# A change to a kernel

A Trainium2 kernel in raw Bass. Each change is traced through the code before it is run; then its result is given, and at the end why.

## The inputs

From the reference program:

~~~python
kernel_name = 'mk_gnn_preln_d4_gnn_r8_6fb394'
~~~

The reference program's inputs, by name, type and shape:

~~~text
x: float32 [6250, 96]
src: int32 [200000]
dst: int32 [200000]
edge_attr_32: float32 [200000, 32]
L0_gnn_W1_l: float32 [96, 96]
L0_gnn_b1: float32 [96]
L0_gnn_W1_r: float32 [96, 96]
L0_gnn_W2_l: float32 [96, 96]
L0_gnn_b2: float32 [96]
L0_gnn_W2_r: float32 [96, 96]
L1_gnn_W_self: float32 [96, 96]
L1_gnn_W_neigh: float32 [96, 96]
L1_gnn_b: float32 [96]
L2_gnn_W1_msg: float32 [96, 96]
L2_gnn_W1_edge: float32 [32, 96]
L2_gnn_W1_root: float32 [96, 96]
L2_gnn_b1: float32 [96]
L2_gnn_W2_msg: float32 [96, 96]
L2_gnn_W2_edge: float32 [32, 96]
L2_gnn_W2_root: float32 [96, 96]
L2_gnn_b2: float32 [96]
L3_gnn_W1: float32 [96, 96]
L3_gnn_b1: float32 [96]
L3_gnn_W2: float32 [96, 96]
L3_gnn_b2: float32 [96]
L3_gnn_gn1_w: float32 [96]
L3_gnn_gn1_b: float32 [96]
L3_gnn_gn1_a: float32 [96]
L3_gnn_gn2_w: float32 [96]
L3_gnn_gn2_b: float32 [96]
L3_gnn_gn2_a: float32 [96]
~~~

## The kernel

This version passes the check below. Parts that the changes do not touch are left out, as marked.

~~~python
from contextlib import ExitStack
import concourse.bass as bass
from concourse import mybir
P = 128
N, E, D, DE = 6250, 200000, 96, 32
TILES = -(-N // P)
NPAD = TILES * P
GROUP = 7
GROUPS = TILES // GROUP
HALF = 16
STEP = 2 * HALF
STEPS = -(-E // (P * STEP))
SLOTS = STEPS * STEP
TAIL = E - (P - 1) * SLOTS
MAIN, REST = 112, 15
QUAD = P // DE
BIG = 3.4028235e38
PAD_NODE = 8191
SRC_BITS = 13
WIN = 8
WINDOWS = NPAD // WIN
ROW = 32
ROWS = P * SLOTS // ROW
WIN_TILES = 3
WIN_ROWS = WIN_TILES * P // ROW
WIN_GROUP = 112
WIN_GROUPS = WINDOWS // WIN_GROUP
WIN_BLOCKS = TILES // WIN_GROUPS
QUARTER = 4
HOT_ROWS = QUARTER * WIN_TILES
CELLS = WIN * TILES
MAX_COUNT = 16.0
A_BUFS = 4
PARTS = 3
EPS = 1e-5
WEIGHTS = ["L0_gnn_W1_l", "L0_gnn_W1_r", "L0_gnn_W2_l", "L0_gnn_W2_r", "L1_gnn_W_self",
           "L1_gnn_W_neigh", "L2_gnn_W1_msg", "L2_gnn_W1_root", "L2_gnn_W2_msg",
           "L2_gnn_W2_root", "L3_gnn_W1", "L3_gnn_W2"]
BIASES = {"L0_gnn_W1_l": "L0_gnn_b1", "L0_gnn_W2_l": "L0_gnn_b2", "L1_gnn_W_self": "L1_gnn_b",
          "L2_gnn_W1_root": "L2_gnn_b1", "L2_gnn_W2_root": "L2_gnn_b2",
          "L3_gnn_W1": "L3_gnn_b1", "L3_gnn_W2": "L3_gnn_b2"}
NORMS = ["L3_gnn_gn1_w", "L3_gnn_gn1_b", "L3_gnn_gn1_a", "L3_gnn_gn2_w", "L3_gnn_gn2_b",
         "L3_gnn_gn2_a"]
STAGES = [
    ("setup",),
    ("norm",),
    ("edges", "h", "sum", "mean"),
    ("project", [("agg", "L0_gnn_W1_l"), ("h", "L0_gnn_W1_r")], "relu", "h2"),
    ("edges", "h2", "sum", "mean"),
    ("project", [("agg", "L0_gnn_W2_l"), ("h2", "L0_gnn_W2_r")], "add", "x"),
    ("norm",),
    ("edges", "h", "sum", "mean"),
    ("project", [("h", "L1_gnn_W_self"), ("agg", "L1_gnn_W_neigh")], "add", "x"),
    ("norm",),
    ("project", [("h", "L2_gnn_W1_msg")], "copy", "agg"),
    ("edges", "agg", "max", "some"),
    ("project", [("h", "L2_gnn_W1_root")], "leaky", "h2"),
    ("project", [("h2", "L2_gnn_W2_msg")], "copy", "agg"),
    ("edges", "agg", "max", "some"),
    ("project", [("h2", "L2_gnn_W2_root")], "leaky_add", "x"),
    ("norm",),
    ("edges", "h", "sum", "some"),
    ("project", [("agg", "L3_gnn_W1")], "copy", "agg2"),
    ("graphnorm", 0, "h", "h2"),
    ("edges", "h2", "sum", "some"),
    ("project", [("agg", "L3_gnn_W2")], "copy", "agg2"),
    ("graphnorm", 1, "h2", "x"),
]
def numbered():
    seen = {}
    for i, s in enumerate(STAGES):
        yield i, seen.get(s[0], 0), s
        seen[s[0]] = seen.get(s[0], 0) + 1
PASSES = [s for s in STAGES if s[0] == "edges"]
LOADS = 2 + len(WEIGHTS) + len(BIASES) + 2 * QUAD + len(NORMS)
class Chain:
    def __init__(self, engine, sem):
        self.engine, self.sem, self.n, self.reg, self.per = engine, sem, 0, None, 0
    def __call__(self, ins):
        self.n += 1
        ins.then_inc(self.sem, 1)
        self.engine.wait_ge(self.sem, self.n if self.reg is None else self.reg * self.per + self.n)
    def enter(self, reg, per, first=0):
        self.reg, self.per, self.at, self.first = reg, per, self.n, first
        self.n -= first * per
    def leave(self, trips):
        assert self.n == self.at + self.per - self.first * self.per
        self.n, self.reg = self.at + self.per * trips, None
def place(k):
    how = PASSES[k][2]
    return how, sum(s[2] == how for s in PASSES[:k])
def build(nc, a, out):
    f32, bf16, i32, f8 = mybir.dt.float32, mybir.dt.bfloat16, mybir.dt.int32, mybir.dt.float8e4
    ALU = mybir.AluOpType
    ACT = mybir.ActivationFunctionType
    AX = mybir.AxisListType
    with ExitStack() as ctx:
        def sb(name, shape, dt=f32):
            return ctx.enter_context(nc.sbuf_tensor(name, shape, dt))
        def sem(name):
            return ctx.enter_context(nc.semaphore(name))
        table = nc.dram_tensor("table", (NPAD, D), f32, kind="Internal").ap()
        running = nc.dram_tensor("running", (P * SLOTS, D), f32, kind="Internal").ap()
        keys = nc.dram_tensor("keys", (ROWS, ROW), i32, kind="Internal").ap()
        sample_rows = nc.dram_tensor("sample_rows", (P, SLOTS // ROW), f32, kind="Internal").ap()
        starts = nc.dram_tensor("starts", (NPAD + 1,), f32, kind="Internal").ap()
        adjacency = nc.dram_tensor("adjacency", (TILES, P, TILES * P // 2), bf16, kind="Internal").ap()
        edge_tail = nc.dram_tensor("edge_tail", (SLOTS, DE), f32, kind="Internal").ap()
        x = sb("x_sb", [P, TILES, D])
        h = sb("h_sb", [P, TILES, D])
        h2 = sb("h2_sb", [P, TILES, D])
        agg = sb("agg_sb", [P, TILES, D])
        tmp = sb("tmp_sb", [P, TILES, D])
        node_tile = {"x": x, "h": h, "h2": h2, "agg": agg, "agg2": tmp}
# ... lines 115 to 119 left out
        EDGE_WORDS, BLOCK_WORDS = 2 * HALF * (2 * D + DE), TILES * P // 4
# ... lines 121 to 125 left out
        parts = edge_buf[:, 0:TILES * PARTS * D // 2].bitcast(bf16).rearrange("p (t k f) -> p t k f", k=PARTS, f=D)
# ... lines 127 to 134 left out
        ident = sb("ident", [P, P])
# ... lines 136 to 188 left out
        end_i = sb("end_i", [P, TILES], i32)
        some = sb("some", [P, TILES])
        mean_scale = sb("mean_scale", [P, TILES])
        stat = sb("stat", [P, 2, TILES])
        prev_i = sb("prev_i", [P, 1], i32)
        col = sb("col", [P, 8])
        first_i = sb("first_i", [P, 1], i32)
# ... lines 196 to 198 left out
        w_all = sb("w_all", [D + 1, len(WEIGHTS), D])
        w_edge = sb("w_edge", [P, 2, QUAD, D])
        norm_p = sb("norm_p", [P, len(NORMS), D])
        node_stage = sb("node_stage", [P, 2, GROUP, D])
        nodeT = sb("nodeT", [D + 1, 2, GROUP, P])
        g_sum = sb("g_sum", [P, D])
        g_a = sb("g_a", [P, D])
        g_b = sb("g_b", [P, D])
        g_c = sb("g_c", [P, D])
        ps = ctx.enter_context(nc.psum_tensor("ps", [P, 8, 512], f32))
        ps_nodeT = [ps[0:D, 2 * i:2 * i + 2, :].rearrange("p b (t n) -> p (b t) n", n=P)[:, 0:GROUP, :]
                    for i in range(2)]
        ps_out = ps[:, 4:6, :].rearrange("p b (t n) -> p (b t) n", n=P)[:, 0:GROUP, 0:D]
        ps_outw = ps[:, 4:6, :].rearrange("p b (t n) -> p (b t) n", n=P)
        ps_eaT = [ps[:, i, :].rearrange("p (q n) -> p q n", n=P) for i in range(2)]
        ps_edge = ps[:, 2:6, 0:QUAD * D]
        ps_dec = ps[:, 0:2 * WIN_TILES, CELLS:CELLS + WIN_GROUP].rearrange("p (v k) n -> p v k n", v=2)
        ps_cells = ps[:, :, 0:CELLS].rearrange("p (b w) c -> p b w c", b=2)
        ps_bad = ps[:, 7, 0:1]
        ps_firsts = ps[:, 6, 0:P]
        ps_lastT = ps[0:D, 7, 0:P]
        ps_carry = ps[:, 7, 128:128 + D]
# ... lines 221 to 238 left out
        drained = sem("drained")
        std_in = sem("std_in")
        std_out = sem("std_out")
        sum_in = sem("sum_in")
        sum_out = sem("sum_out")
        def edge_set(name, passes):
            return dict(
                steps=sem(f"{name}_steps"),
                table_stored=sem(f"{name}_table_stored"),
                idx_ready=[sem(f"{name}_idx_ready{i}") for i in range(2)],
                gathered=[[sem(f"{name}_gathered{n}_{i}") for i in range(2)] for n in range(passes)],
                scanned=[sem(f"{name}_scanned{i}") for i in range(2)],
                stored=[sem(f"{name}_stored{i}") for i in range(2)],
                lastT_ready=sem(f"{name}_lastT_ready"),
                chain_ready=sem(f"{name}_chain_ready"),
                carry_ready=sem(f"{name}_carry_ready"),
                row_gathered=sem(f"{name}_row_gathered"),
                row_fixed=sem(f"{name}_row_fixed"),
                row_stored=sem(f"{name}_row_stored"),
                agg_gathered=sem(f"{name}_agg_gathered"))
        sets = {"sum": edge_set("sum", 5), "max": edge_set("max", 2)}
        ea_loaded = [sem(f"ea_loaded{i}") for i in range(2)]
        ea_turned = [sem(f"ea_turned{i}") for i in range(2)]
        eaT_ready = [sem(f"eaT_ready{i}") for i in range(2)]
        edge_ready = [sem(f"edge_ready{i}") for i in range(2)]
        edge_used = sem("edge_used")
        keys_made = sem("keys_made")
        keys_stored = sem("keys_stored")
        firsts_wide = sem("firsts_wide")
        firsts_turned = sem("firsts_turned")
# ... lines 269 to 284 left out
        bad_summed = sem("bad_summed")
        ok_ready = sem("ok_ready")
        dense_steps = sem("dense_steps")
        parts_ready = sem("parts_ready")
        a_loaded = [sem(f"a_loaded{i}") for i in range(A_BUFS)]
        a_used = [sem(f"a_used{i}") for i in range(A_BUFS)]
        acc_used = sem("acc_used")
        out_stored = sem("out_stored")
        marks = sem("marks")
        EDGE_PARTS = [(0, MAIN), (MAIN, P - 1), (P - 1, P)]
        def by_tile(v):
            return v.rearrange("(t p) f -> p t f", p=P)
# ... lines 297 to 300 left out
        LAST = TILES - 1
        LAST_N = N - LAST * P
# ... lines 303 to 305 left out
            def load_edges(to, v, done):
                for p0, p1 in EDGE_PARTS:
                    part = v[p0 * SLOTS:min(p1 * SLOTS, E)]
                    w = part.shape[0] // (p1 - p0)
                    sp.dma_start(to[p0:p1, 0:w], part.rearrange("(p s) -> p s", s=w)).then_inc(done, 16)
            def store_running(r, hf, q, n):
                sp.wait_ge(q["scanned"][hf], r + STEPS * n + 2)
                sp.dma_start(running_rows[:, bass.ds(r * (STEP * D) + hf * HALF * D, HALF * D)],
                             run[:, hf, :, :].rearrange("p s f -> p (s f)")).then_inc(q["stored"][hf], 16)
            def load_attributes(r, hf):
                at = bass.ds(r * (STEP * DE) + hf * HALF * DE, HALF * DE)
                for p0, p1 in EDGE_PARTS:
                    v = a["edge_attr_32"][p0 * SLOTS:p1 * SLOTS, :] if p1 < P else edge_tail
                    sp.dma_start(ea[p0:p1, hf, :, :].rearrange("p s f -> p (s f)"),
                                 v.rearrange("(p s) f -> p (s f)", s=SLOTS)[:, at]).then_inc(ea_loaded[hf], 16)
# ... lines 321 to 347 left out
            def store_blocks(first, end):
                with sp.Fori(first, end) as g:
                    for i in range(WIN_BLOCKS):
                        sp.wait_ge(cells_copied, g * (4 * WIN_BLOCKS) + 4 * i + 4 + 2)
                        sp.sem_inc(marks, 1)
                        sp.dma_start(adjacency[bass.ds(g * WIN_BLOCKS + i, 1), :, :].rearrange("a p n -> (a p) n"),
                                     block_stage[:, i, :, :].rearrange("p t n -> p (t n)").bitcast(bf16)
                                     ).then_inc(block_stored, 16)
                        sp.wait_ge(block_stored, g * (16 * WIN_BLOCKS) + 16 * i + 16)
                        sp.sem_inc(stage_free, 1)
# ... lines 358 to 405 left out
        def _(pool):
# ... lines 407 to 415 left out
            def gather(to, frm, idx, done):
                pool.indirect_dma_start(to, None, frm, bass.IndirectOffsetOnAxis(ap=idx, axis=0)
                                        ).then_inc(done, 16)
# ... lines 419 to 437 left out
            def edge_pass(q, n):
                with pool.Fori(0, STEPS) as r:
                    for hf in range(2):
                        pool.wait_ge(q["table_stored"], 16 * (n + 1))
                        pool.wait_ge(q["idx_ready"][hf], r + (STEPS + 1) * n + 1)
                        pool.wait_ge(q["scanned"][hf], r + STEPS * n + 1)
                        pool.sem_inc(marks, 1)
                        for s in range(HALF):
                            gather(msg[:, hf, s, :], table, idx_stage[:, hf, s:s + 1], q["gathered"][n][hf])
                for hf in range(2):
                    pool.wait_ge(q["stored"][hf], 16 * STEPS * (n + 1) + 16)
                gather(fix_row[:, :], running, first_i[:, :], q["row_gathered"])
                pool.wait_ge(q["row_fixed"], n + 1)
                pool.indirect_dma_start(running, bass.IndirectOffsetOnAxis(ap=first_i[:, :], axis=0),
                                        fixed[:, :], None).then_inc(q["row_stored"], 16)
                pool.wait_ge(q["row_stored"], 16 * (n + 1))
                for t in range(TILES):
                    gather(agg[:, t, :], running, end_i[:, t:t + 1], q["agg_gathered"])
            pool.wait_ge(ok_ready, 1)
            dense = pool.value_load(ok_i[0:1, 0:1], min_val=0, max_val=1)
            for i, k, stage in numbered():
# ... lines 459 to 467 left out
        def _(act):
            for s in (lhs_ready, *eaT_ready):
                act.sem_inc(s, 1)
            act.sem_inc(cells_copied, 2)
            def copy_keys(g):
                act.wait_ge(dec_turned, g + 1)
                for v in range(2):
                    at = bass.ds(g * (WIN_GROUP // QUARTER), WIN_GROUP // QUARTER)
                    act.copy(colsT[:, v, at, :, :].rearrange("p q j w -> p j q w"),
                             ps_dec[:, v, :, :].rearrange("p j (q w) -> p j q w", w=QUARTER)
                             ).then_inc(colsT_ready, 1)
            def copy_blocks(g):
                for i in range(WIN_BLOCKS):
                    act.wait_ge(stage_free, g * WIN_BLOCKS + i + 1)
                    for c in range(4):
                        cells = ps_cells[:, c % 2, :, :]
                        act.wait_ge(cells_ready, g * (4 * WIN_BLOCKS) + 4 * i + c + 3)
                        act.activation(junk[:, c % 2, :].rearrange("p (w c) -> p w c", c=CELLS), cells, ACT.Relu,
                                       bias=neg_max[:, :],
                                       accum_out=over[:, bass.ds(g * (4 * WIN_BLOCKS) + 4 * i + c, 1)])
                        act.copy(block_stage[:, i, :, c * 32:(c + 1) * 32].rearrange("p t (w d) -> p w d t", d=WIN),
                                 cells.rearrange("p w (d t) -> p w d t", t=TILES), saturate=False
                                 ).then_inc(cells_copied, 1)
            copy_keys(0)
            with act.Fori(0, WIN_GROUPS - 1) as g:
                copy_keys(g + 1)
                copy_blocks(g)
            copy_blocks(WIN_GROUPS - 1)
            roots = 0
            for i, k, stage in numbered():
                act.wait_ge(stage_done, i)
                if stage[0] in ("norm", "graphnorm"):
                    roots += 1
                    v = stat[:, 1, :] if stage[0] == "norm" else g_b[:, :]
                    act.wait_ge(std_in, roots)
                    act.activation(v, v, ACT.Sqrt).then_inc(std_out, 1)
                elif stage[0] == "project":
                    n = len(stage[1])
                    with act.Fori(0, GROUPS) as r:
                        act.wait_ge(transposed, r + GROUPS * k + 1)
                        for j, (name, _) in enumerate(stage[1]):
                            last = act.copy(node_stage[:, j, :, :],
                                            node_tile[name][:, bass.ds(r * GROUP, GROUP), :])
                        last.then_inc(staged, 1)
                        act.wait_ge(transposed, r + GROUPS * k + 2)
                        act.wait_ge(projected, r + GROUPS * k + 1)
                        for j in range(n):
                            last = act.copy(nodeT[0:D, j, :, :], ps_nodeT[j])
                        last.then_inc(lhs_ready, 1)
                elif stage[0] == "edges" and stage[2] == "max":
                    m = place(k)[1]
                    with act.Fori(0, STEPS) as r:
                        for hf in range(2):
                            act.wait_ge(ea_turned[hf], r + STEPS * m + 1)
                            act.wait_ge(edge_ready[hf], r + STEPS * m + 1)
                            act.copy(eaT[:, hf, :, :], ps_eaT[hf]).then_inc(eaT_ready[hf], 1)
        @block.tensor
        def _(pe):
            for s in (transposed, projected, *edge_ready, *a_used):
                pe.sem_inc(s, 1)
# ... lines 528 to 530 left out
            pe.wait_ge(firsts_wide, 1)
            pe.transpose(ps_firsts, firsts[:, :], ident[:, :]).then_inc(firsts_turned, 1)
            pe.wait_ge(wide_ready, 1)
            pe.transpose(ps_lastT, wide[:, :], ident[:, :]).then_inc(wideT_ready, 1)
# ... lines 535 to 562 left out
            pe.wait_ge(bad_ready, 1)
            pe.matmul(ps_bad, ones[:, :], bad[:, 0:1], start=True, stop=True).then_inc(bad_summed, 1)
            pe.wait_ge(ok_ready, 1)
            dense = pe.value_load(ok_i[0:1, 0:1], min_val=0, max_val=1)
            def dense_pass(n):
                pe.wait_ge(parts_ready, n + 1)
                with pe.Fori(0, GROUPS) as r:
                    for b in range(GROUP):
                        buf = b % A_BUFS
                        uses = len(range(buf, GROUP, A_BUFS))
                        pe.wait_ge(a_loaded[buf], r * (16 * uses) + 16 * (uses * GROUPS * n + b // A_BUFS + 1))
                        pe.wait_ge(acc_used, r * GROUP + TILES * n + b + 1)
                        pe.sem_inc(marks, 1)
                        for t in range(TILES):
                            last = pe.matmul(ps[:, b, 0:PARTS * D], a_buf[:, buf, t, :],
                                             parts[:, t, :, :].rearrange("p k f -> p (k f)"),
                                             start=(t == 0), stop=(t == TILES - 1))
                        last.then_inc(a_used[buf], 1)
            def mend(q, n):
                pe.wait_ge(q["scanned"][1], STEPS * (n + 1) + 1)
                pe.transpose(ps_lastT, run[:, 1, HALF - 1, :], ident[:, :]).then_inc(q["lastT_ready"], 1)
                pe.wait_ge(q["chain_ready"], n + 1)
                pe.transpose(ps_carry, chainT[:, 0:P], ident[0:D, 0:D]).then_inc(q["carry_ready"], 1)
            sums = 0
            for i, k, stage in numbered():
# ... lines 588 to 609 left out
                elif stage[0] == "edges":
# ... lines 611 to 616 left out
                    else:
                        with pe.Fori(0, STEPS) as r:
                            for hf in range(2):
# ... lines 620 to 625 left out
                                last.then_inc(ea_turned[hf], 1)
                                pe.wait_ge(eaT_ready[hf], r + STEPS * m + 2)
                                pe.wait_ge(edge_used, r * 2 + 2 * STEPS * m + hf + 1)
                                for g in range(HALF // QUAD):
                                    last = pe.matmul(ps_edge[:, g, :], eaT[:, hf, g, :],
                                                     w_edge[:, m, :, :].rearrange("p q f -> p (q f)"),
                                                     start=True, stop=True)
                                last.then_inc(edge_ready[hf], 1)
                        mend(sets[how], m)
        @block.vector
        def _(dve):
            chain = Chain(dve, dve_done)
# ... lines 638 to 642 left out
            dve.sem_inc(build_hot, 1)
            def end_stage(ins, i):
                ins.then_inc(stage_done, 1)
                dve.wait_ge(stage_done, i + 1)
            def over_tiles(v):
                return v.unsqueeze(1).to_broadcast([P, TILES, D])
            def over_features(v):
                return v.unsqueeze(2).to_broadcast([P, TILES, D])
            for v, value in ((src, 0), (dst_i, PAD_NODE), (prev_i, -1), (ones, 1.0),
                             (w_edge, 0.0), (w_all[D:D + 1, :, :], 0.0), (nodeT[D:D + 1, :, :, :], 1.0),
                             (chainT[:, 0:1], 0.0), (edge_buf, 0.0), (bad, 0.0), (neg_max, -MAX_COUNT), (keep[:, 0:1], 0.0)):
# ... lines 654 to 664 left out
            def below(near, table_row, v, rows):
                shape = [near.shape[0], near.shape[1], near.shape[2]]
                chain(dve.tensor_tensor(near, table_row, v.unsqueeze(2).to_broadcast(shape), ALU.is_lt))
                chain(dve.tensor_reduce(rows, near, AX.X, ALU.add))
            def find_partition(v, near, find):
                n, g = v.shape[0], v.shape[1]
                below(near, firsts[0:n, :].unsqueeze(1).to_broadcast([n, g, P]), v, find[0][:, :])
                chain(dve.tensor_scalar(find[0][:, :], find[0][:, :], -1.0, 0.0, ALU.add, ALU.max))
            def find_row(v, rows, find, idx):
                below(rows, rows, v, find[1][:, :])
                chain(dve.tensor_scalar(find[1][:, :], find[1][:, :], -1.0, 0.0, ALU.add, ALU.max))
                chain(dve.scalar_tensor_tensor(out=find[0][:, :], in0=find[0][:, :], scalar=float(SLOTS // ROW),
                                               in1=find[1][:, :], op0=ALU.mult, op1=ALU.add))
                dve.tensor_copy(idx[:, :], find[0][:, :]).then_inc(find_ready, 1)
            def count_below(v, rows_i, near, find):
                chain(dve.tensor_scalar(rows_i, rows_i, SRC_BITS, None, ALU.logical_shift_right))
                below(near, rows_i, v, find[1][:, :])
# ... lines 682 to 733 left out
            def one_hot(to, v, c):
                n = to.shape[2]
                shape = [P, HOT_ROWS, n // 2, 2]
                return dve.tensor_tensor(
                    to.rearrange("p m (n t) -> p m n t", t=2),
                    iota_c[:, 0:n].rearrange("p (n t) -> p n t", t=2).unsqueeze(1).to_broadcast(shape),
                    cols[:, v, c * HOT_ROWS:(c + 1) * HOT_ROWS, :].unsqueeze(2).to_broadcast(shape), ALU.is_equal)
# ... lines 741 to 781 left out
            chain(dve.tensor_reduce(bad[:, 1:2], over[:, :], AX.X, ALU.max))
            dve.tensor_tensor(bad[:, 0:1], bad[:, 0:1], bad[:, 1:2], ALU.max).then_inc(bad_ready, 1)
            dve.wait_ge(bad_summed, 1)
            dve.tensor_scalar(ok_i[:, :], ps_bad, 0.0, None, ALU.is_equal).then_inc(ok_ready, 1)
            dve.wait_ge(ok_ready, 1)
            dense = dve.value_load(ok_i[0:1, 0:1], min_val=0, max_val=1)
            end_stage(dve.tensor_copy(col[:, 7:8], col[:, 7:8]), 0)
            masks = [keep[:, :], crossT[:, :], join]
            def dense_pass(n, source, scale):
                step = dense_chain
                step(dve.tensor_copy(parts[:, :, 0, :], source[:, :, :]))
                step(dve.tensor_tensor(tmp[:, :, :], source[:, :, :], parts[:, :, 0, :], ALU.subtract))
                step(dve.tensor_copy(parts[:, :, 1, :], tmp[:, :, :]))
                dve.tensor_tensor(parts[:, :, 2, :], tmp[:, :, :], parts[:, :, 1, :], ALU.subtract
                                  ).then_inc(parts_ready, 1)
                with dve.Fori(0, GROUPS) as r:
                    step.enter(r, GROUP)
                    for b in range(GROUP):
                        buf = b % A_BUFS
                        uses = len(range(buf, GROUP, A_BUFS))
                        dve.wait_ge(a_used[buf], r * uses + uses * GROUPS * n + b // A_BUFS + 2)
                        dve.wait_ge(acc_used, r * GROUP + TILES * n + b + GROUP)
                        step(dve.tensor_reduce(part_sum[:, b % 2, :],
                                               ps[:, b, 0:PARTS * D].rearrange("p (k f) -> p f k", k=PARTS),
                                               AX.X, ALU.add))
                        dve.tensor_scalar(agg[:, bass.ds(r * GROUP + b, 1), :].rearrange("p t f -> p (t f)"),
                                          part_sum[:, b % 2, :], scale[:, bass.ds(r * GROUP + b, 1)], None, ALU.mult
                                          ).then_inc(acc_used, 1)
                    step.leave(GROUPS)
                dve.wait_ge(acc_used, TILES * (n + 1) + GROUP)
            def edge_pass(how, n, scale):
                q, step = sets[how], gather_chain[how]
                op0, op1 = (ALU.mult, ALU.add) if how == "sum" else (ALU.min, ALU.max)
                step(dve.memset(run[:, 1, HALF - 1, :], 0.0))
                for hf in range(2):
                    dve.tensor_copy(idx_stage[:, hf, :], src[:, hf * HALF:(hf + 1) * HALF]
                                    ).then_inc(q["idx_ready"][hf], 1)
                with dve.Fori(0, STEPS) as r:
                    step.enter(r, 2 * HALF)
                    for hf in range(2):
                        step(dve.tensor_copy(keep_stage[:, hf, :], keep[:, bass.ds(r * STEP + hf * HALF, HALF)]))
                        dve.wait_ge(q["gathered"][n][hf], r * (16 * HALF) + 16 * HALF)
                        dve.tensor_copy(idx_stage[:, hf, :], src[:, bass.ds(r * STEP + STEP + hf * HALF, HALF)]
                                        ).then_inc(q["idx_ready"][hf], 1)
                        if how == "max":
                            dve.wait_ge(edge_ready[hf], r + STEPS * n + 2)
                            v = msg[:, hf, :, :].rearrange("p (g q) f -> p g (q f)", q=QUAD)
                            dve.tensor_tensor(v, v, ps_edge, ALU.add).then_inc(edge_used, 1)
                            dve.wait_ge(edge_used, r * 2 + 2 * STEPS * n + hf + 2)
                        dve.wait_ge(q["stored"][hf], r * 16 + 16 * STEPS * n + 16)
                        prev = run[:, 1 - hf, HALF - 1, :]
                        for s in range(HALF):
                            last = dve.scalar_tensor_tensor(
                                out=run[:, hf, s, :], in0=prev, scalar=keep_stage[:, hf, s:s + 1],
                                in1=msg[:, hf, s, :], op0=op0, op1=op1)
                            prev = run[:, hf, s, :]
                            if s < HALF - 1:
                                step(last)
                        last.then_inc(q["scanned"][hf], 1)
                        dve.wait_ge(q["scanned"][hf], r + STEPS * n + 2)
                    step.leave(STEPS)
                dve.wait_ge(q["lastT_ready"], n + 1)
                dve.tensor_tensor_scan(chainT[:, 1:P + 1], crossT[:, :], ps_lastT, 0.0, op0, op1
                                       ).then_inc(q["chain_ready"], 1)
                dve.wait_ge(q["carry_ready"], n + 1)
                dve.wait_ge(q["row_gathered"], 16 * (n + 1))
                dve.scalar_tensor_tensor(out=fixed[:, :], in0=ps_carry, scalar=join, in1=fix_row[:, :],
                                         op0=op0, op1=op1).then_inc(q["row_fixed"], 1)
                dve.wait_ge(q["agg_gathered"], 16 * TILES * (n + 1))
                step(dve.tensor_tensor(agg[:, :, :], agg[:, :, :], over_features(scale[:, :]), ALU.mult))
            roots = sums = groups = 0
            for i, k, stage in numbered():
                if stage[0] == "norm":
                    roots += 1
                    m, v = stat[:, 0, :], stat[:, 1, :]
                    chain(dve.tensor_reduce(m, x[:, :, :], AX.X, ALU.add))
                    chain(dve.tensor_scalar(m, m, -1.0 / D, None, ALU.mult))
                    chain(dve.tensor_tensor(tmp[:, :, :], x[:, :, :], over_features(m), ALU.add))
                    chain(dve.tensor_tensor(h[:, :, :], tmp[:, :, :], tmp[:, :, :], ALU.mult))
                    chain(dve.tensor_reduce(v, h[:, :, :], AX.X, ALU.add))
                    dve.tensor_scalar(v, v, 1.0 / D, EPS, ALU.mult, ALU.add).then_inc(std_in, 1)
                    dve.wait_ge(std_out, roots)
                    chain(dve.reciprocal(v, v))
                    chain(dve.tensor_tensor(h[:, :, :], tmp[:, :, :], over_features(v), ALU.mult))
                    end_stage(dve.tensor_scalar(h[:, :, :], h[:, :, :], 0.0, None, ALU.max), i)
                elif stage[0] == "project":
                    _, _, how, to = stage
                    to = node_tile[to]
                    steps = {"relu": 0, "add": 0, "copy": 0, "leaky": 1, "leaky_add": 2}[how]
                    with dve.Fori(0, GROUPS) as r:
                        chain.enter(r, steps)
                        at = (slice(None), bass.ds(r * GROUP, GROUP), slice(None))
                        dve.wait_ge(projected, r + GROUPS * k + 2)
                        if how == "relu":
                            last = dve.tensor_scalar(to[at], ps_out, 0.0, None, ALU.max)
                        elif how == "add":
                            last = dve.tensor_tensor(to[at], to[at], ps_out, ALU.add)
                        elif how == "copy":
                            last = dve.tensor_copy(to[at], ps_out)
                        else:
                            chain(dve.tensor_tensor(tmp[at], agg[at], ps_out, ALU.add))
                            c = h2 if how == "leaky" else tmp
                            last = dve.scalar_tensor_tensor(out=c[at], in0=tmp[at], scalar=0.01, in1=tmp[at],
                                                            op0=ALU.mult, op1=ALU.max)
                            if how == "leaky_add":
                                chain(last)
                                last = dve.tensor_tensor(x[at], x[at], tmp[at], ALU.add)
                        last.then_inc(drained, 1)
                        chain.leave(GROUPS)
                    dve.wait_ge(drained, GROUPS * (k + 1) + 1)
                    end_stage(dve.tensor_copy(col[:, 7:8], col[:, 7:8]), i)
                elif stage[0] == "graphnorm":
                    _, which, identity, to = stage
                    w, b, scale = (norm_p[:, 3 * which + j, :] for j in range(3))
                    def mask_pads():
                        chain(dve.tensor_scalar(tmp[:, LAST, :], tmp[:, LAST, :], valid, None, ALU.mult))
                    def sum_nodes(v):
                        dve.tensor_reduce(g_sum[:, :], v[:, :, :].rearrange("p t f -> p f t"), AX.X,
                                          ALU.add).then_inc(sum_in, 1)
# ... lines 901 to 922 left out
                    if to == "x":
                        chain(last)
                        last = dve.tensor_tensor(x[:, :, :], x[:, :, :], h2[:, :, :], ALU.add)
                    end_stage(last, i)
                elif stage[0] == "edges":
                    how, n = place(k)
                    scale = {"mean": mean_scale, "some": some}[stage[3]]
                    if how == "sum":
                        with dve.If(dense):
                            dense_pass(n, node_tile[stage[1]], scale)
                        with dve.Else():
                            edge_pass(how, n, scale)
                    else:
# ... lines 936 to 944 left out
_INS = ["x", "src", "dst", "edge_attr_32", "L2_gnn_W1_edge", "L2_gnn_W2_edge"] + WEIGHTS + list(BIASES.values()) + NORMS
def kernel(**inputs):
# ... lines 947 to 951 left out
    for name in _INS:
        v = np.ascontiguousarray(inputs[name])
        arrays[f"in_{name}"] = v
        aps[name] = nc.dram_tensor(f"in_{name}", v.shape, mybir.dt.from_np(v.dtype), kind="ExternalInput").ap()
    out = nc.dram_tensor("out", (N, D), mybir.dt.float32, kind="ExternalOutput").ap()
# ... lines 957 to 960 left out
~~~

## The check

Each version is built for the chip and then run in the instruction-level simulator with its race detector on. The run must end, and the outputs must be finite and agree with the reference within bounds. A version can fail by a data race, a semaphore race, a deadlock, NaN or inf, wrong values, a read of memory that it has not written, or a refusal by the build. The simulator fills memory that was never written with NaN and refuses most reads of bytes that still belong to an earlier tile.

## Change 1, to the kernel above

~~~diff
--- before.py
+++ after.py
@@ -43,27 +43,23 @@
          "L3_gnn_gn2_a"]
 STAGES = [
     ("setup",),
-    ("norm",),
-    ("edges", "h", "sum", "mean"),
-    ("project", [("agg", "L0_gnn_W1_l"), ("h", "L0_gnn_W1_r")], "relu", "h2"),
-    ("edges", "h2", "sum", "mean"),
-    ("project", [("agg", "L0_gnn_W2_l"), ("h2", "L0_gnn_W2_r")], "add", "x"),
-    ("norm",),
-    ("edges", "h", "sum", "mean"),
-    ("project", [("h", "L1_gnn_W_self"), ("agg", "L1_gnn_W_neigh")], "add", "x"),
-    ("norm",),
-    ("project", [("h", "L2_gnn_W1_msg")], "copy", "agg"),
-    ("edges", "agg", "max", "some"),
-    ("project", [("h", "L2_gnn_W1_root")], "leaky", "h2"),
-    ("project", [("h2", "L2_gnn_W2_msg")], "copy", "agg"),
-    ("edges", "agg", "max", "some"),
-    ("project", [("h2", "L2_gnn_W2_root")], "leaky_add", "x"),
-    ("norm",),
-    ("edges", "h", "sum", "some"),
-    ("project", [("agg", "L3_gnn_W1")], "copy", "agg2"),
+    ("norm", "norm parts"),
+    ("edges", "h", "sum", "mean", None),
+    ("project", [("agg", "L0_gnn_W1_l"), ("h", "L0_gnn_W1_r")], "relu", "h2", "parts", None),
+    ("edges", "h2", "sum", "mean", None),
+    ("project", [("agg", "L0_gnn_W2_l"), ("h2", "L0_gnn_W2_r")], "add", "x", "norm parts", None),
+    ("edges", "h", "sum", "mean", None),
+    ("project", [("h", "L1_gnn_W_self"), ("agg", "L1_gnn_W_neigh")], "add", "x", "norm", None),
+    ("project", [("h", "L2_gnn_W1_msg")], "copy", "agg", "", None),
+    ("edges", "agg", "max", "some", ("h", "L2_gnn_W1_root", "h2")),
+    ("project", [("h2", "L2_gnn_W2_msg")], "copy", "agg", "", (0, "h2", "leaky")),
+    ("edges", "agg", "max", "some", ("h2", "L2_gnn_W2_root", "h")),
+    ("combine", (1, "h", "leaky_add"), "norm parts"),
+    ("edges", "h", "sum", "some", None),
+    ("project", [("agg", "L3_gnn_W1")], "copy", "agg2", "", None),
     ("graphnorm", 0, "h", "h2"),
-    ("edges", "h2", "sum", "some"),
-    ("project", [("agg", "L3_gnn_W2")], "copy", "agg2"),
+    ("edges", "h2", "sum", "some", None),
+    ("project", [("agg", "L3_gnn_W2")], "copy", "agg2", "", None),
     ("graphnorm", 1, "h2", "x"),
 ]
 def numbered():
@@ -189,7 +185,8 @@
         end_i = sb("end_i", [P, TILES], i32)
         some = sb("some", [P, TILES])
         mean_scale = sb("mean_scale", [P, TILES])
-        stat = sb("stat", [P, 2, TILES])
+        group_mean = sb("group_mean", [P, GROUP])
+        group_var = sb("group_var", [P, GROUP])
         prev_i = sb("prev_i", [P, 1], i32)
         col = sb("col", [P, 8])
         first_i = sb("first_i", [P, 1], i32)
@@ -214,6 +211,8 @@
         ps_edge = ps[:, 2:6, 0:QUAD * D]
         ps_dec = ps[:, 0:2 * WIN_TILES, CELLS:CELLS + WIN_GROUP].rearrange("p (v k) n -> p v k n", v=2)
         ps_cells = ps[:, :, 0:CELLS].rearrange("p (b w) c -> p b w c", b=2)
+        ps_rootT = ps[0:D, 6, 0:P]
+        ps_root = ps[:, 7, 384:384 + D]
         ps_bad = ps[:, 7, 0:1]
         ps_firsts = ps[:, 6, 0:P]
         ps_lastT = ps[0:D, 7, 0:P]
@@ -255,13 +254,19 @@
                 row_gathered=sem(f"{name}_row_gathered"),
                 row_fixed=sem(f"{name}_row_fixed"),
                 row_stored=sem(f"{name}_row_stored"),
-                agg_gathered=sem(f"{name}_agg_gathered"))
+                agg_gathered=[sem(f"{name}_agg_gathered{g}") for g in range(GROUPS)])
         sets = {"sum": edge_set("sum", 5), "max": edge_set("max", 2)}
         ea_loaded = [sem(f"ea_loaded{i}") for i in range(2)]
         ea_turned = [sem(f"ea_turned{i}") for i in range(2)]
         eaT_ready = [sem(f"eaT_ready{i}") for i in range(2)]
         edge_ready = [sem(f"edge_ready{i}") for i in range(2)]
         edge_used = sem("edge_used")
+        root_staged = sem("root_staged")
+        root_turned = sem("root_turned")
+        root_lhs_ready = sem("root_lhs_ready")
+        root_projected = sem("root_projected")
+        root_copied = sem("root_copied")
+        combined = sem("combined")
         keys_made = sem("keys_made")
         keys_stored = sem("keys_stored")
         firsts_wide = sem("firsts_wide")
@@ -285,7 +290,6 @@
         bad_summed = sem("bad_summed")
         ok_ready = sem("ok_ready")
         dense_steps = sem("dense_steps")
-        parts_ready = sem("parts_ready")
         a_loaded = [sem(f"a_loaded{i}") for i in range(A_BUFS)]
         a_used = [sem(f"a_used{i}") for i in range(A_BUFS)]
         acc_used = sem("acc_used")
@@ -452,7 +456,7 @@
                                         fixed[:, :], None).then_inc(q["row_stored"], 16)
                 pool.wait_ge(q["row_stored"], 16 * (n + 1))
                 for t in range(TILES):
-                    gather(agg[:, t, :], running, end_i[:, t:t + 1], q["agg_gathered"])
+                    gather(agg[:, t, :], running, end_i[:, t:t + 1], q["agg_gathered"][t // GROUP])
             pool.wait_ge(ok_ready, 1)
             dense = pool.value_load(ok_i[0:1, 0:1], min_val=0, max_val=1)
             for i, k, stage in numbered():
@@ -493,34 +497,63 @@
                 copy_keys(g + 1)
                 copy_blocks(g)
             copy_blocks(WIN_GROUPS - 1)
+            def group_root(r, before):
+                act.wait_ge(std_in, r + before + 1)
+                act.activation(group_var[:, :], group_var[:, :], ACT.Sqrt).then_inc(std_out, 1)
             roots = 0
             for i, k, stage in numbered():
                 act.wait_ge(stage_done, i)
-                if stage[0] in ("norm", "graphnorm"):
+                if stage[0] == "graphnorm":
+                    act.wait_ge(std_in, roots + 1)
+                    act.activation(g_b[:, :], g_b[:, :], ACT.Sqrt).then_inc(std_out, 1)
                     roots += 1
-                    v = stat[:, 1, :] if stage[0] == "norm" else g_b[:, :]
-                    act.wait_ge(std_in, roots)
-                    act.activation(v, v, ACT.Sqrt).then_inc(std_out, 1)
+                elif stage[0] in ("norm", "combine"):
+                    for r in range(GROUPS):
+                        group_root(r, roots)
+                    roots += GROUPS
                 elif stage[0] == "project":
-                    n = len(stage[1])
-                    with act.Fori(0, GROUPS) as r:
+                    n, norm, waits = len(stage[1]), "norm" in stage[4], stage[5] is not None
+                    def stage_group(r):
                         act.wait_ge(transposed, r + GROUPS * k + 1)
+                        if waits:
+                            act.wait_ge(combined, r + 1)
                         for j, (name, _) in enumerate(stage[1]):
                             last = act.copy(node_stage[:, j, :, :],
                                             node_tile[name][:, bass.ds(r * GROUP, GROUP), :])
                         last.then_inc(staged, 1)
+                    def copy_turned(r):
                         act.wait_ge(transposed, r + GROUPS * k + 2)
                         act.wait_ge(projected, r + GROUPS * k + 1)
                         for j in range(n):
                             last = act.copy(nodeT[0:D, j, :, :], ps_nodeT[j])
                         last.then_inc(lhs_ready, 1)
+                    stage_group(0)
+                    with act.Fori(0, GROUPS - 1) as r:
+                        copy_turned(r)
+                        stage_group(r + 1)
+                        if norm:
+                            group_root(r, roots)
+                    copy_turned(GROUPS - 1)
+                    if norm:
+                        group_root(GROUPS - 1, roots)
+                        roots += GROUPS
                 elif stage[0] == "edges" and stage[2] == "max":
                     m = place(k)[1]
+                    source, _, to = stage[4]
                     with act.Fori(0, STEPS) as r:
+                        act.copy(node_stage[:, 0, 0, :], node_tile[source][:, bass.ds(r, 1), :]
+                                 .rearrange("p t f -> p (t f)")).then_inc(root_staged, 1)
                         for hf in range(2):
                             act.wait_ge(ea_turned[hf], r + STEPS * m + 1)
                             act.wait_ge(edge_ready[hf], r + STEPS * m + 1)
                             act.copy(eaT[:, hf, :, :], ps_eaT[hf]).then_inc(eaT_ready[hf], 1)
+                            if hf == 0:
+                                act.wait_ge(root_turned, r + STEPS * m + 1)
+                                act.copy(nodeT[0:D, 0, 0, :], ps_rootT).then_inc(root_lhs_ready, 1)
+                            else:
+                                act.wait_ge(root_projected, r + STEPS * m + 1)
+                                act.copy(node_tile[to][:, bass.ds(r, 1), :].rearrange("p t f -> p (t f)"),
+                                         ps_root).then_inc(root_copied, 1)
         @block.tensor
         def _(pe):
             for s in (transposed, projected, *edge_ready, *a_used):
@@ -565,7 +598,6 @@
             pe.wait_ge(ok_ready, 1)
             dense = pe.value_load(ok_i[0:1, 0:1], min_val=0, max_val=1)
             def dense_pass(n):
-                pe.wait_ge(parts_ready, n + 1)
                 with pe.Fori(0, GROUPS) as r:
                     for b in range(GROUP):
                         buf = b % A_BUFS
@@ -631,6 +663,14 @@
                                                      w_edge[:, m, :, :].rearrange("p q f -> p (q f)"),
                                                      start=True, stop=True)
                                 last.then_inc(edge_ready[hf], 1)
+                                if hf == 0:
+                                    pe.wait_ge(root_staged, r + STEPS * m + 1)
+                                    pe.transpose(ps_rootT, node_stage[:, 0, 0, :], ident[:, :]
+                                                 ).then_inc(root_turned, 1)
+                                else:
+                                    pe.wait_ge(root_lhs_ready, r + STEPS * m + 1)
+                                    pe.matmul(ps_root, nodeT[:, 0, 0, :], w_all[:, WEIGHTS.index(stage[4][1]), :],
+                                              start=True, stop=True).then_inc(root_projected, 1)
                         mend(sets[how], m)
         @block.vector
         def _(dve):
@@ -646,8 +686,6 @@
                 dve.wait_ge(stage_done, i + 1)
             def over_tiles(v):
                 return v.unsqueeze(1).to_broadcast([P, TILES, D])
-            def over_features(v):
-                return v.unsqueeze(2).to_broadcast([P, TILES, D])
             for v, value in ((src, 0), (dst_i, PAD_NODE), (prev_i, -1), (ones, 1.0),
                              (w_edge, 0.0), (w_all[D:D + 1, :, :], 0.0), (nodeT[D:D + 1, :, :, :], 1.0),
                              (chainT[:, 0:1], 0.0), (edge_buf, 0.0), (bad, 0.0), (neg_max, -MAX_COUNT), (keep[:, 0:1], 0.0)):
@@ -787,13 +825,8 @@
             dense = dve.value_load(ok_i[0:1, 0:1], min_val=0, max_val=1)
             end_stage(dve.tensor_copy(col[:, 7:8], col[:, 7:8]), 0)
             masks = [keep[:, :], crossT[:, :], join]
-            def dense_pass(n, source, scale):
+            def dense_pass(n, scale):
                 step = dense_chain
-                step(dve.tensor_copy(parts[:, :, 0, :], source[:, :, :]))
-                step(dve.tensor_tensor(tmp[:, :, :], source[:, :, :], parts[:, :, 0, :], ALU.subtract))
-                step(dve.tensor_copy(parts[:, :, 1, :], tmp[:, :, :]))
-                dve.tensor_tensor(parts[:, :, 2, :], tmp[:, :, :], parts[:, :, 1, :], ALU.subtract
-                                  ).then_inc(parts_ready, 1)
                 with dve.Fori(0, GROUPS) as r:
                     step.enter(r, GROUP)
                     for b in range(GROUP):
@@ -809,6 +842,11 @@
                                           ).then_inc(acc_used, 1)
                     step.leave(GROUPS)
                 dve.wait_ge(acc_used, TILES * (n + 1) + GROUP)
+            def take_group(q, n, g, scale, step):
+                dve.wait_ge(q["agg_gathered"][g], 16 * GROUP * (n + 1))
+                at = (slice(None), slice(g * GROUP, (g + 1) * GROUP), slice(None))
+                step(dve.tensor_tensor(agg[at], agg[at], scale[:, at[1]].unsqueeze(2).to_broadcast([P, GROUP, D]),
+                                       ALU.mult))
             def edge_pass(how, n, scale):
                 q, step = sets[how], gather_chain[how]
                 op0, op1 = (ALU.mult, ALU.add) if how == "sum" else (ALU.min, ALU.max)
@@ -847,47 +885,96 @@
                 dve.wait_ge(q["row_gathered"], 16 * (n + 1))
                 dve.scalar_tensor_tensor(out=fixed[:, :], in0=ps_carry, scalar=join, in1=fix_row[:, :],
                                          op0=op0, op1=op1).then_inc(q["row_fixed"], 1)
-                dve.wait_ge(q["agg_gathered"], 16 * TILES * (n + 1))
-                step(dve.tensor_tensor(agg[:, :, :], agg[:, :, :], over_features(scale[:, :]), ALU.mult))
-            roots = sums = groups = 0
+                if how == "sum":
+                    for g in range(GROUPS):
+                        take_group(q, n, g, scale, step)
+            def split(v, w, at):
+                chain(dve.tensor_copy(parts[:, at[1], 0, :], v[at]))
+                chain(dve.tensor_tensor(w[at], v[at], parts[:, at[1], 0, :], ALU.subtract))
+                chain(dve.tensor_copy(parts[:, at[1], 1, :], w[at]))
+                chain(dve.tensor_tensor(parts[:, at[1], 2, :], w[at], parts[:, at[1], 1, :], ALU.subtract))
+            STEPS_OF = {"": 0, "norm": 7, "parts": 4, "norm parts": 11}
+            def go_on(then, to, r, before):
+                at = (slice(None), bass.ds(r * GROUP, GROUP), slice(None))
+                shape = [P, GROUP, D]
+                if "norm" in then:
+                    m, v = group_mean[:, :], group_var[:, :]
+                    dve.sem_inc(marks, 1)
+                    chain(dve.tensor_reduce(m, x[at], AX.X, ALU.add))
+                    chain(dve.tensor_scalar(m, m, -1.0 / D, None, ALU.mult))
+                    chain(dve.tensor_tensor(tmp[at], x[at], m.unsqueeze(2).to_broadcast(shape), ALU.add))
+                    chain(dve.tensor_tensor(h[at], tmp[at], tmp[at], ALU.mult))
+                    dve.sem_inc(marks, 1)
+                    chain(dve.tensor_reduce(v, h[at], AX.X, ALU.add))
+                    dve.tensor_scalar(v, v, 1.0 / D, EPS, ALU.mult, ALU.add).then_inc(std_in, 1)
+                    dve.wait_ge(std_out, r + before + 1)
+                    chain(dve.reciprocal(v, v))
+                    chain(dve.scalar_tensor_tensor(out=h[at], in0=tmp[at], scalar=0.0,
+                                                   in1=v.unsqueeze(2).to_broadcast(shape),
+                                                   op0=ALU.max, op1=ALU.mult))
+                    to = h
+                if "parts" in then:
+                    split(to, tmp, at)
+            def combine(what, g):
+                n, base, how = what
+                at = (slice(None), slice(g * GROUP, (g + 1) * GROUP), slice(None))
+                base = node_tile[base]
+                take_group(sets["max"], n, g, some, chain)
+                chain(dve.tensor_tensor(tmp[at], agg[at], base[at], ALU.add))
+                c = base if how == "leaky" else tmp
+                last = dve.scalar_tensor_tensor(out=c[at], in0=tmp[at], scalar=0.01, in1=tmp[at],
+                                                op0=ALU.mult, op1=ALU.max)
+                if how == "leaky":
+                    last.then_inc(combined, 1)
+                else:
+                    chain(last)
+                    chain(dve.tensor_tensor(x[at], x[at], tmp[at], ALU.add))
+            roots = sums = 0
             for i, k, stage in numbered():
                 if stage[0] == "norm":
-                    roots += 1
-                    m, v = stat[:, 0, :], stat[:, 1, :]
-                    chain(dve.tensor_reduce(m, x[:, :, :], AX.X, ALU.add))
-                    chain(dve.tensor_scalar(m, m, -1.0 / D, None, ALU.mult))
-                    chain(dve.tensor_tensor(tmp[:, :, :], x[:, :, :], over_features(m), ALU.add))
-                    chain(dve.tensor_tensor(h[:, :, :], tmp[:, :, :], tmp[:, :, :], ALU.mult))
-                    chain(dve.tensor_reduce(v, h[:, :, :], AX.X, ALU.add))
-                    dve.tensor_scalar(v, v, 1.0 / D, EPS, ALU.mult, ALU.add).then_inc(std_in, 1)
-                    dve.wait_ge(std_out, roots)
-                    chain(dve.reciprocal(v, v))
-                    chain(dve.tensor_tensor(h[:, :, :], tmp[:, :, :], over_features(v), ALU.mult))
-                    end_stage(dve.tensor_scalar(h[:, :, :], h[:, :, :], 0.0, None, ALU.max), i)
+                    with dve.Fori(0, GROUPS) as r:
+                        chain.enter(r, STEPS_OF[stage[1]])
+                        go_on(stage[1], h, r, roots)
+                        chain.leave(GROUPS)
+                    roots += GROUPS
+                    end_stage(dve.tensor_copy(col[:, 7:8], col[:, 7:8]), i)
+                elif stage[0] == "combine":
+                    dve.wait_ge(root_copied, STEPS * (stage[1][0] + 1))
+                    for g in range(GROUPS):
+                        combine(stage[1], g)
+                        go_on(stage[2], h, g, roots)
+                    roots += GROUPS
+                    end_stage(dve.tensor_copy(col[:, 7:8], col[:, 7:8]), i)
                 elif stage[0] == "project":
-                    _, _, how, to = stage
+                    _, _, how, to, then, what = stage
                     to = node_tile[to]
-                    steps = {"relu": 0, "add": 0, "copy": 0, "leaky": 1, "leaky_add": 2}[how]
-                    with dve.Fori(0, GROUPS) as r:
-                        chain.enter(r, steps)
+                    def take_product(r):
                         at = (slice(None), bass.ds(r * GROUP, GROUP), slice(None))
                         dve.wait_ge(projected, r + GROUPS * k + 2)
                         if how == "relu":
                             last = dve.tensor_scalar(to[at], ps_out, 0.0, None, ALU.max)
                         elif how == "add":
                             last = dve.tensor_tensor(to[at], to[at], ps_out, ALU.add)
-                        elif how == "copy":
+                        else:
                             last = dve.tensor_copy(to[at], ps_out)
-                        else:
-                            chain(dve.tensor_tensor(tmp[at], agg[at], ps_out, ALU.add))
-                            c = h2 if how == "leaky" else tmp
-                            last = dve.scalar_tensor_tensor(out=c[at], in0=tmp[at], scalar=0.01, in1=tmp[at],
-                                                            op0=ALU.mult, op1=ALU.max)
-                            if how == "leaky_add":
-                                chain(last)
-                                last = dve.tensor_tensor(x[at], x[at], tmp[at], ALU.add)
                         last.then_inc(drained, 1)
-                        chain.leave(GROUPS)
+                        if then:
+                            dve.wait_ge(drained, r + GROUPS * k + 2)
+                            go_on(then, to, r, roots)
+                    if what:
+                        dve.wait_ge(root_copied, STEPS * (what[0] + 1))
+                        combine(what, 0)
+                        for g in range(GROUPS):
+                            if g + 1 < GROUPS:
+                                combine(what, g + 1)
+                            take_product(g)
+                    else:
+                        with dve.Fori(0, GROUPS) as r:
+                            chain.enter(r, STEPS_OF[then])
+                            take_product(r)
+                            chain.leave(GROUPS)
+                    if "norm" in then:
+                        roots += GROUPS
                     dve.wait_ge(drained, GROUPS * (k + 1) + 1)
                     end_stage(dve.tensor_copy(col[:, 7:8], col[:, 7:8]), i)
                 elif stage[0] == "graphnorm":
@@ -923,13 +1010,17 @@
                     if to == "x":
                         chain(last)
                         last = dve.tensor_tensor(x[:, :, :], x[:, :, :], h2[:, :, :], ALU.add)
+                    else:
+                        chain(last)
+                        split(h2, tmp, (slice(None),) * 3)
+                        last = dve.tensor_copy(col[:, 7:8], col[:, 7:8])
                     end_stage(last, i)
                 elif stage[0] == "edges":
                     how, n = place(k)
                     scale = {"mean": mean_scale, "some": some}[stage[3]]
                     if how == "sum":
                         with dve.If(dense):
-                            dense_pass(n, node_tile[stage[1]], scale)
+                            dense_pass(n, scale)
                         with dve.Else():
                             edge_pass(how, n, scale)
                     else:
~~~

### Trace

1. The diff, hunk by hunk.
- STAGES: norms are folded into projects, the root projects move into the max passes, and a "combine" stage is added.
- `stat` becomes `group_mean` and `group_var`.
- New `ps_rootT` (bank 6) and `ps_root` (bank 7, columns 384:480).
- `agg_gathered` becomes seven semaphores per set; six root and `combined` semaphores are added.
- `parts_ready` is removed.
- Pool gathers increment `agg_gathered[t // GROUP]`.
- ACT: `group_root`, a pipelined project loop, three root copies per max step.
- PE: the `parts_ready` wait goes; a root transpose and matmul are added per step.
- DVE: `over_features` goes, the split leaves `dense_pass`; `take_group`, `split`, `go_on`, `combine` and new stage code arrive; graphnorm 0 splits `h2`.

2. Constants. TILES = 49, GROUPS = 7, STEPS = ceil(200000/4096) = 49. So `node_tile[source][:, bass.ds(r, 1), :]` with r = 0..48 covers every tile and stays in bounds. Semaphores grow by 12 + 6 − 1 = 17. The total cannot be formed, since declarations at lines 221 to 238 and 269 to 284 are left out. SBUF shrinks.

3. Sqrt handshake. Are counts equal on both engines? Stage 1 has before = 0: ACT waits `std_in >= r+1`, DVE waits `std_out >= r+1`. Both add 7 per normed stage: stages 1, 5, 7 and 12 give 28. ACT's graphnorm waits for 29, then 30. DVE's graphnorm wait is in lines 901 to 922, left out. `group_var` is rewritten in trip r+1 only after `chain(dve.reciprocal(v, v))` and the chained multiply of trip r. `STEPS_OF`: five chained steps before the Sqrt and two after make 7; `split` has 4; the sum is 11, matching the table.

4. Project loop on ACT. `stage_group(r + 1)` waits `transposed >= r+7k+2`, meaning the transposes of group r have read `node_stage`. For r = 5 it stages group 6, and `copy_turned(6)` follows the loop. Is there a cycle with `group_root(r)`? It needs DVE's `take_product(r)`, which needs `projected`, which needs `lhs_ready` from `copy_turned(r)`, already issued. PE's project code (lines 588 to 609) is left out. Stages 5 and 7 rewrite `h[at]` for group r after `projected >= r+7k+2`, which follows the staging of that group, so ACT's read is over.

5. Stage 10 with `combine`. ACT stages group g of `h2` after `combined >= g+1`; `combined` is raised only here, seven times. `take_product(g)` overwrites `agg` group g after `combine(g)` read it: `take_group` waited `agg_gathered[g] >= 112` for n = 0 and the read was chained. In stage 12, n = 1 gives 224. Each semaphore is waited at its full count for the pass, so the partial counts of several DMAs in flight cannot meet it early.

6. `parts` without `parts_ready`. `parts` aliases `edge_buf`. Each sum pass (stages 2, 4, 6, 13, 16) is preceded by a chained split in stages 1, 3, 5, 12, 15, before `end_stage`. PE's wait on `stage_done` would sit in left-out lines. In stage 12 each group of `parts` is rewritten after `row_fixed` and that group's `agg` gathers, which follow the last `stored` waits. The printed part holds.

7. Root staging on ACT. Trip r writes `node_stage[:, 0, 0, :]`; PE read it for trip r−1, and ACT waited `root_turned >= (r-1)+49m+1` in that trip. `nodeT[0:D, 0, 0, :]` is rewritten in trip r after `root_projected` of trip r−1 was awaited. `ps_rootT` is rewritten by PE in trip r after `root_lhs_ready` of trip r−1. PE rewrites `ps_root` in trip r+1 after `root_lhs_ready >= r+49m+2`, raised by a copy that ACT issues after its `ps_root` read on the strict FIFO queue. Operands are fp32, PSUM reads by ACT, writes by PE: legal. No cycle appears: `root_staged` is raised first in each trip.

8. Bank 7 at the end of a max pass. Three tensors now share it: `ps_lastT` (columns 0:128), `ps_carry` (128:224) and `ps_root` (384:480). Last trip, r = 48, m = 0:
- PE: `pe.matmul(ps_root, ...).then_inc(root_projected, 1)` brings `root_projected` to 49.
- ACT: `act.wait_ge(root_projected, 49)`, then `act.copy(node_tile[to][...], ps_root).then_inc(root_copied, 1)` reads bank 7 on all 128 partitions.
- PE: `mend` does `pe.wait_ge(q["scanned"][1], STEPS * (n + 1) + 1)`, value 50, then `pe.transpose(ps_lastT, ...)` writes bank 7 on partitions 0 to 95.

9. Does anything put ACT's read before that transpose? The 50th `scanned[1]` comes from DVE's last scan. DVE's waits before it are `gathered`, `edge_ready[1] >= 50`, `edge_used` and `stored`. `edge_ready[1]` is raised by the edge matmuls, which PE issues before the root matmul. PE's own waits on ACT in that trip, `eaT_ready`, `root_staged` and `root_lhs_ready`, come from copies issued before the `ps_root` copy. `root_copied` is awaited only by DVE, in the following stage: `dve.wait_ge(root_copied, STEPS * (what[0] + 1))`. `mend` is printed whole and follows the loop directly. So no semaphore path runs from ACT's last `ps_root` read to the transpose into `ps_lastT`.

10. Do disjoint columns help? The Trainium skill, "PSUM — Partial Sum Buffer", states that two different engines on one bank and quadrant collide even at disjoint columns, reads against reads included, and that PSUM must be guarded by bank and quadrant rather than by address. ACT's read spans quadrants 0 to 3 and the transpose writes quadrants 0 to 2. The later `tensor_tensor_scan` reading `ps_lastT` and the transpose into `ps_carry` are equally unordered against that copy. This is an unguarded bank pair, and it recurs at m = 1 with values 98 and 99.

11. Remaining places. Bank 6: `ps_firsts` is used in setup only, and `ps_edge` uses banks 2 to 5, `ps_eaT` banks 0 and 1. Values: `max(tmp, 0) * v` equals the old multiply then max, as `v` is positive. The stage 11 root overwrites `h`, which was last needed as the source in stage 9. The bias row comes through `nodeT` row 96, still 1.0, against `w_all` row 96. These agree with the old result.

12. Weighing. Counts, bounds and values close on the printed lines. The one open fault is bank 7: the missing order exists on every schedule, although in time the copy probably ends before sixteen chained scan steps do, so wrong data is unlikely and the finding depends on the race detector judging by order and by bank. Max passes do not sit under `If(dense)` on the printed lines, so stage 9 reaches it. The forecast is a PSUM bank race between ACT's last `ps_root` copy and `mend`'s transpose into `ps_lastT`.

Verdict before the run: it fails with a data race (chance of passing: 33 in 100).

### Result

The version failed with a data race.

~~~text
PsumBankConflict: PSUM bank conflict (core 0): PE WRITE(ps) and the earlier Activation READ(ps) both use PSUM bank 7, partitions 0-31, and nothing orders them: the earlier instruction is Activation instruction #770 and engine PE is only synchronized with Activation instructions through #769.
Prior Instruction I-4041 : ACT TensorCopy out=[dt.float32@h2_sb_set:R[Activation_tmp_4042][[4704, 128], [1, 96]]] in=[dt.float32@ps_set+3968:[[4096, 128], [1, 96]]]  update:S[root_copied]++1
Current Instruction I-6253 :  PE Matmult wait:S[max_scanned1]>=50 out=[dt.float32@ps_set+3584:[[4096, 96], [1, 128]]] in=[dt.float32@ident_set:[[128, 128], [1, 128]], dt.float32@edge_and_blocks_set+6048:[[13440, 128], [1, 96]]] start_tensor_calc=True stop_tensor_calc=True is_transpose=True tile_size=(128, 128) tile_position=(0, 0)  update:S[max_lastT_ready]++1
~~~

## Trying a fix

Steps 8 to 10 found it: Activation #770 (I-4041, updating `root_copied`) reads bank 7; PE's I-6253 transpose waits `max_scanned1` >= 50, reaching only #769. The repair makes PE await the 49th or 98th `root_copied` before `mend`, which also covers `ps_carry` and DVE's later reads.

~~~diff
--- before.py
+++ after.py
@@ -672,4 +672,5 @@
                                     pe.matmul(ps_root, nodeT[:, 0, 0, :], w_all[:, WEIGHTS.index(stage[4][1]), :],
                                               start=True, stop=True).then_inc(root_projected, 1)
+                        pe.wait_ge(root_copied, STEPS * (m + 1))
                         mend(sets[how], m)
         @block.vector
~~~

The wait holds the PE queue until ACT's last `ps_root` read of the pass is complete, so both `mend` transposes follow it. ACT's 49 increments per pass need only root matmuls already issued, so no cycle arises, and increments of the second pass come later than the counted ones. No semaphore or space is added. The remaining risk is a fault in the new `combine`, split or group norm code, which the stop in the first max pass left untested. Chance of passing: 80 in 100.

The patched version passed the check.

The run confirms that ordering PE after the last `ps_root` copy of each max pass removes the conflict; the patched version was not run on a chip. The patch cures the fault and gives up only the overlap of that copy with `mend`'s first transpose. One phrase of the forecast is wrong: "split or group norm code, which the stop in the first max pass left untested". Stages 1, 3, 5 and 7 had already run `go_on`.

## Why change 1 failed

The deciding rule comes from the Trainium skill, "PSUM — Partial Sum Buffer": two engines that access one bank and quadrant at the same time collide even at disjoint columns. Before the change `mend` was safe because ACT did not read bank 7 in a max pass.

On a chip an actual overlap raises `PSUM_COLLISION` and can corrupt the read. The 16 scan steps before the transpose likely make overlap rare; that timing is not run.

The trace in hindsight. The forecast was right, by the right cause. Steps 8 to 10 decided it, and they hold.

Steps 3, 4 and 6 rested partly on left-out lines (DVE's graphnorm wait, PE's project code, PE's `stage_done` wait), and step 2 could not total the semaphores. The patched version adds only the `root_copied` wait and passes, which settles those doubts for the simulator. Step 12's doubt is settled too: the detector judges by order and by bank. The scan and `ps_carry` pairs named in step 10 are closed by the same wait.

To carry over. When a change places a new PSUM tensor in a bank that code after the loop also uses, check that the last trip's access by one engine is ordered before another engine's next access to the same bank and quadrant, by a wait, direct or through other engines' waits, on its completion or on that of a later compute or drain instruction in the same in-order queue. Disjoint columns in the same bank and quadrant do not separate them.
